# A change to a kernel

A Trainium2 kernel in raw Bass. Each change is traced through the code before it is run; then its result is given, and at the end why.

## The inputs

The reference program's inputs, by name, type and shape:

~~~text
L0_attn_x: float32 [4, 512, 256]
L0_attn_Wqkv: float32 [256, 768]
L0_attn_bqkv: float32 [768]
L0_attn_Wout: float32 [256, 256]
L0_attn_bout: float32 [256]
L0_ffn_gate_w: float32 [8, 256]
L0_ffn_gate_b: float32 [8]
L0_ffn_w1: float32 [8, 512, 256]
L0_ffn_b1: float32 [8, 512]
L0_ffn_w2: float32 [8, 256, 256]
L0_ffn_b2: float32 [8, 256]
L1_attn_Wq: float32 [256, 256]
L1_attn_bq: float32 [256]
L1_attn_Wk: float32 [128, 256]
L1_attn_bk: float32 [128]
L1_attn_Wv: float32 [128, 256]
L1_attn_bv: float32 [128]
L1_attn_Wo: float32 [256, 256]
L1_attn_bo: float32 [256]
L1_attn_rand_matrix: float32 [8, 16]
L1_ffn_W1: float32 [1024, 256]
L1_ffn_W2: float32 [256, 1024]
L1_ffn_W3: float32 [1024, 256]
~~~

## The kernel

This version passes the check below. Parts that the changes do not touch are left out, as marked.

~~~python
from contextlib import ExitStack
import numpy as np
import concourse.bass as bass
from concourse import mybir
ALU = mybir.AluOpType
ACT = mybir.ActivationFunctionType
F32 = mybir.dt.float32
F32R = mybir.dt.float32r
U32 = mybir.dt.uint32
I32 = mybir.dt.int32
AX_X = mybir.AxisListType.X
P = 128
BATCH, SEQ, D = 4, 512, 256
TOKENS = BATCH * SEQ
TILES = TOKENS // P
BATCH_P = P // BATCH
BT = SEQ // P
KC = D // P
EPS = 1e-5
E, I = 8, 256
# ... lines 21 to 23 left out
H, HD = 16, 16
# ... lines 25 to 36 left out
def f32(ap):
    return ap.bitcast(F32)
# ... lines 39 to 50 left out
class Norm:
    def __init__(self, nc, sem, g, tag, slots, rows=None):
# ... lines 53 to 58 left out
        self.xn_done = s("xn_done")
        self.turned = s("turned")
        self.hi_done = s("hi_done")
        self.lo_done = s("lo_done")
    def xn(self):
        return self.g.xn if self.rows is None else self.rows
# ... lines 65 to 84 left out
    def normalise_tiles(self, b, tiles, x_block):
        nc, g, q = self.nc, self.g, self.slot(b)
        for i in tiles:
            last = nc.vector.tensor_scalar(self.xn()[:, q, i, :], x_block(i), g.bn2[:, q, i, 0:1],
# ... lines 89 to 98 left out
    def normalise(self, dve, b, x_block):
# ... lines 100 to 103 left out
        for i in range(BT):
            last = nc.vector.tensor_scalar(self.xn()[:, q, i, :], x_block(i), g.bn2[:, q, i, 0:1],
                                           g.rstd[:, q, i:i + 1], ALU.subtract, ALU.mult)
        last.then_inc(self.xn_done, 1)
    def turn(self, pe, b, banks):
        nc, g, q = self.nc, self.g, self.slot(b)
        pe.wait_ge(self.xn_done, b + 1)
        if not isinstance(b, int) or b >= self.slots:
            pe.wait_ge(self.lo_done, b - self.slots + 1)
        for k in range(KC):
            for i in range(BT):
                last = nc.tensor.transpose(g.ps[:, banks + k, i * P:(i + 1) * P],
                                           self.xn()[:, q, i, k * P:(k + 1) * P], g.ident[:, :])
        last.then_inc(self.turned, 1)
    def high(self, act, b, banks, xt_hi):
        act.wait_ge(self.turned, b + 1)
        self.nc.scalar.activation(xt_hi, self.g.ps[:, banks:banks + KC, :], ACT.Copy) \
            .then_inc(self.hi_done, 1)
    def low(self, dve, b, banks, xt_hi, xt_lo):
        dve.wait_ge(self.hi_done, b + 1)
        self.nc.vector.tensor_tensor(xt_lo, self.g.ps[:, banks:banks + KC, :], f32(xt_hi),
                                     ALU.subtract).then_inc(self.lo_done, 1)
class Choice:
# ... lines 127 to 134 left out
    def gates(self, pe, b, bank):
        nc, g = self.nc, self.g
        pe.wait_ge(self.norm.lo_done, b + 1)
# ... lines 138 to 148 left out
    def out_of_gates(self, act, b, bank):
# ... lines 150 to 152 left out
        self.nc.scalar.activation(self.across[:, b % self.slots, :], self.g.ps[0:2 * E, bank, :], ACT.Copy) \
# ... lines 154 to 179 left out
def program(nc, ins, out):
    with ExitStack() as ctx:
        sb = lambda n, shape, dt=F32: ctx.enter_context(nc.sbuf_tensor(n, shape, dt))
        sem = lambda n: ctx.enter_context(nc.semaphore(n))
        g = Shared()
        g.ps = ctx.enter_context(nc.psum_tensor("ps", [P, 8, 512], F32))
        g.x = sb("x", [P, TILES, D])
        g.turned_dram = [nc.dram_tensor(f"x_turned{n}", (TOKENS, D), F32, kind="Internal").ap() for n in range(2)]
# ... lines 188 to 215 left out
        g.xn_dram = nc.dram_tensor("xn_rows", (TOKENS, D), F32, kind="Internal").ap()
# ... lines 217 to 235 left out
        f.xn = nc.alloc_sbuf_tensor_at("xn", [P, 2, BT, D], F32, offset=f.base)
        f.xt = [nc.alloc_sbuf_tensor_at(f"xt{q}", [P, 2, KC, SEQ], F32R, offset=f.base + (q + 1) * 8192) for q in range(2)]
# ... lines 238 to 240 left out
        f.first_norm = Norm(nc, sem, g, "had0_norm", 2, f.xn)
# ... lines 242 to 251 left out
        f.table = sb("table", [P, 2, 2, SEQ])
# ... lines 253 to 261 left out
def by_tiles(rows, b):
    return rows.rearrange("(t p) d -> p t d", p=P)[:, b * BT:(b + 1) * BT, :]
def by_sixteens(rows):
    return rows.rearrange("(p a) d -> p a d", a=TILES)
def by_heads(rows, b):
    return rows[b * SEQ:(b + 1) * SEQ, :].rearrange("(h q) d -> q h d", h=TILES)
def load_back(sp, g, b):
    for r in range(2):
        sp.dma_start(g.back[:, b, r, :, :], by_tiles(g.made_dram[r * TOKENS:(r + 1) * TOKENS, :], b)) \
# ... lines 271 to 276 left out
class Region:
    def __init__(self, nc, ctx, name, size):
        self.nc, self.name = nc, name
        self.base = self.at = nc.sbuf_base
        self.end = self.base + size
        ctx.enter_context(nc.sbuf_tensor(name, [P, size // 4], F32))
    def __call__(self, name, shape, dt=F32):
        tensor = self.nc.alloc_sbuf_tensor_at(f"{self.name}_{name}", shape, dt, offset=self.at)
        self.at += -(-4 * int(np.prod(shape[1:])) // 32) * 32
        assert self.at <= self.end, (self.name, name, self.at - self.end)
        return tensor
    def again(self):
        self.at = self.base
# ... lines 290 to 315 left out
        last = nc.vector.scalar_tensor_tensor(out=g.x[:, t, :], in0=f.back[:, b % 3, r, i, :],
                                              scalar=g.route[:, r, t:t + 1], in1=g.x[:, t, :],
                                              op0=ALU.mult, op1=ALU.add)
    last.then_inc(f.combined, 1)
def experts_stage(nc, g, ins, which, x_dram, f):
    with ExitStack() as ctx:
        tag = f"moe{which}"
        sb = lambda n, shape, dt=F32: ctx.enter_context(nc.sbuf_tensor(f"{tag}_{n}", shape, dt))
        sem = Semaphores(nc, ctx, tag)
        w = [sb(f"w{q}", [P, E, REC_W1 + REC_W2], F32R) for q in range(2)]
        if which == 0:
            across = sb("across", [2 * E, 2, SEQ])
# ... lines 328 to 359 left out
        g.xn = wide("xn", [P, BATCH, BT, D])
# ... lines 361 to 365 left out
        xt = [narrow(f"xt{q}", [P, 2, KC, SEQ], F32R) for q in range(2)]
# ... lines 367 to 396 left out
        xn_stored = sem("xn_stored")
# ... lines 398 to 409 left out
        else:
            jobs = [(flat(had_r[:, :, :]), later[:, 0:2 * P], flat(ins["had"]))]
            for at in (slice(0, HC // 2), slice(HC // 2, HC)):
                jobs.append((flat(part[0][:, at, :]), flat(part[1][:, at, :]), flat(ins["w2"][:, at, :])))
# ... lines 414 to 424 left out
        def _(sp):
# ... lines 426 to 442 left out
            if which == 0:
# ... lines 444 to 450 left out
                for b in range(BATCH):
                    sp.wait_ge(norm.xn_done, b + 1)
                    sp.dma_start(by_tiles(g.xn_dram[:, :], b), g.xn[:, b, :, :]).then_inc(xn_stored, 16)
# ... lines 454 to 468 left out
            for j, (hi, _, source) in enumerate(jobs):
# ... lines 470 to 478 left out
                if which == 1 and j == 1:
                    for b in range(BATCH):
                        mine = slice(b * BT, (b + 1) * BT)
                        sp.dma_start(g.x[:, mine, :], by_sixteens(g.turned_dram[0])[:, mine, :]).then_inc(x_here[b], 16)
# ... lines 483 to 498 left out
        def _(pool):
# ... lines 500 to 511 left out
            if which == 0:
                pool.wait_ge(xn_stored, 16 * BATCH)
            pool.wait_ge(index_done, 1)
            at = lambda q, n: bass.IndirectOffsetOnAxis(ap=index[:, q, n:n + 1], axis=0)
            def gather(j):
                if j >= AHEAD:
                    pool.wait_ge(x_turned, j - AHEAD + 1)
                for i in range(2):
                    nc.gpsimd.indirect_dma_start(out=xs[:, j % AHEAD, i, :], out_offset=None, in_=g.xn_dram[:, :],
                                                 in_offset=at(0, 2 * j + i)).then_inc(gathered[j % AHEAD], 16)
            def scatter(j):
                pool.wait_ge(out_done, j + 1)
                for i in range(2):
                    nc.gpsimd.indirect_dma_start(out=g.made_dram[:, :], out_offset=at(1, 2 * j + i),
# ... lines 526 to 667 left out
        def _(act):
            def high(e):
                act.wait_ge(rec_here[e], 16)
                raw = w[1 if e < E - LOADED else 0]
                nc.scalar.activation(w[0][:, e, :], f32(raw[:, e, :]), ACT.Copy).then_inc(hi_split, 1)
# ... lines 673 to 676 left out
            def high_biases():
                act.wait_ge(b2_here, 32)
                nc.scalar.activation(b2_hi[:, :], b2_src[:, :], ACT.Copy).then_inc(b_hi, 1)
                act.wait_ge(b1_turned, 1)
                nc.scalar.activation(b1_hi[:, :], Y_BANK, ACT.Copy).then_inc(b_hi, 1)
# ... lines 682 to 704 left out
            else:
# ... lines 706 to 710 left out
                nc.scalar.activation(route_rows[:, :], g.ps[0:2 * TILES, 7, 0:P], ACT.Copy, scale=0.5) \
                    .then_inc(rows_out, 1)
            def high_x(j):
# ... lines 714 to 716 left out
                nc.scalar.activation(xb[0][:, j % 2, :, :, :], x_bank(j), ACT.Copy).then_inc(xhi_done, 1)
# ... lines 718 to 722 left out
            def high_y(j):
# ... lines 724 to 726 left out
                nc.scalar.activation(yb[0][:, j % 2, :, :, :], Y_BANK, ACT.Copy).then_inc(yhi_done, 1)
            def out(j):
# ... lines 729 to 731 left out
                nc.scalar.activation(made[:, j % 2, :, :], O_BANK, ACT.Copy).then_inc(out_done, 1)
            def high_later(j):
                act.wait_ge(later_here, 16 * (j + 1))
                hi = jobs[j][0]
                nc.scalar.activation(hi, later[:, 0:hi.shape[1]], ACT.Copy).then_inc(later_hi, 1)
# ... lines 737 to 748 left out
            if which == 1:
# ... lines 750 to 752 left out
                nc.scalar.activation(g.w3[0][:, :, :], w3_raw[:, :, :], ACT.Copy).then_inc(w3_hi, 1)
                act.wait_ge(mixed, 1)
                nc.scalar.activation(flat(g.w2[0][:, :, :]), flat(g.ps[:, 4:8, :]), ACT.Copy, scale=HID ** -0.5) \
# ... lines 756 to 758 left out
        def _(dve):
# ... lines 760 to 872 left out
            if which == 0:
                dve.wait_ge(xn_stored, 16 * BATCH)
# ... lines 875 to 966 left out
def attention_stage(nc, g, ins):
    with ExitStack() as ctx:
        sb = lambda n, shape, dt=F32: ctx.enter_context(nc.sbuf_tensor(f"att_{n}", shape, dt))
        sem = Semaphores(nc, ctx, "att")
        early = Region(nc, ctx, "att_early", 2 * 3 * D * 4 + BATCH * 2 * BT * D * 4)
        b_src = early("b_src", [P, 3 * D])
        b_hi = early("b_hi", [P, 3 * D], F32R)
        early.again()
        probs = early("probs", [P, 3, 2, 1280])
        summed = early("summed", [P, BT, SEQ])
        turns = Region(nc, ctx, "att_turns", 8192)
        xn = turns("xn", [P, BT, D])
        rot = turns("rot", [P, 2, 2 * D])
        turns.again()
        g.xn = turns("after_xn", [P, 2, BT, D])
        xt = [sb(f"xt{q}", [P, KC, SEQ], F32R) for q in range(2)]
        ct = [sb(f"ct{q}", [P, KC, SEQ], F32R) for q in range(2)]
        b_row = sb("b_row", [P, 3 * D], F32R)
        bout = sb("bout", [P, D])
        rope_c = sb("rope_c", [P, BT, HD])
        rope_s = sb("rope_s", [P, BT, HD])
        mask = sb("mask", [P, SEQ])
        qk = sb("qk", [P, 2, 2 * D])
        part_b = sb("part_b", [P, 2, 2 * D])
# ... lines 991 to 998 stand in the diff
        consts, zeroed, ready, cleared = sem("consts"), sem("zeroed"), sem("ready"), sem("cleared")
        b_hi_done, b_row_done = sem("b_hi_done"), sem("b_row_done")
        combined = sem("combined")
        xn_done, xt_ps, xhi_done, xlo_done = sem("xn_done"), sem("xt_ps"), sem("xhi_done"), sem("xlo_done")
# ... lines 1003 to 1010 stand in the diff
        ct_ps, chi_done, clo_done, out_ps, x_biased, x_added = (
            sem("ct_ps"), sem("chi_done"), sem("clo_done"), sem("out_ps"), sem("x_biased"), sem("x_added"))
        x_stored = sem("x_stored")
        xn_stored = [sem(f"xn_stored{b}") for b in range(BATCH)]
        norm = Norm(nc, sem, g, "norm", BATCH)
        after = Norm(nc, sem, g, "after", 2)
        choice = Choice(nc, sem, g, after, lambda q, b: xt[q][:, :, :], qk[0:2 * E, :, :], 2)
        STEPS = 3
        WIDTH = (H // 2) * STEPS
        ALL = BATCH * WIDTH
        LAG = 7
# ... lines 1022 to 1027 stand in the diff
        def at_step(t, offset):
            return [m for m, (_, begin) in enumerate(AFTER) if begin is not None and t == begin + offset]
        block = ctx.enter_context(nc.Block())
        @block.sync
        def _(sp):
            row = lambda ap: ap.rearrange("(a n) -> a n", a=1)
            sp.dma_start(rope_c[:, :, :], ins["rope_c"]).then_inc(consts, 16)
            sp.dma_start(rope_s[:, :, :], ins["rope_s"]).then_inc(consts, 16)
            sp.dma_start(mask[:, :], ins["mask"]).then_inc(consts, 16)
            sp.dma_start(bout[:, :], row(ins["bout"]).partition_broadcast(P)).then_inc(consts, 16)
            sp.wait_ge(zeroed, 1)
            for r in (0, LO_ROW):
                sp.dma_start(b_src[r:r + 1, :], row(ins["bqkv"])).then_inc(consts, 16)
            load_back(sp, g, 1)
# ... lines 1042 to 1061 stand in the diff
        CONSTS = 16 * 6
        @block.gpsimd
        def _(pool):
            nc.gpsimd.memset(b_src[:, :], 0.0).then_inc(zeroed, 1)
            for q in range(2):
                nc.gpsimd.memset(f32(k_stack[:, q, :, :, 3 * HD:SK]), 1.0)
                nc.gpsimd.memset(f32(q_stack[:, q, :, :, 3 * HD:SK]), 0.0)
                last = nc.gpsimd.memset(v[:, q, :, :, HD:HD + 1], 1.0)
            last.then_inc(ready, 1)
            norm.rstd(pool, 0)
            pool.wait_ge(consts, CONSTS)
            def biased(b):
                pool.wait_ge(xn_done, b + 1)
                rows = g.x[:, b * BT:(b + 1) * BT, :]
                nc.gpsimd.tensor_tensor(rows, rows, bout[:, :].unsqueeze(1).to_broadcast([P, BT, D]), ALU.add) \
                    .then_inc(x_biased, 1)
            def swapped(n):
                pool.wait_ge(qk_out, n + 1)
                if n >= 2:
                    pool.wait_ge(rot_done, n - 1)
                src = qk[:, n % 2, :].rearrange("p (h s e) -> p h s e", s=2, e=HALF)
                dst = part_b[:, n % 2, :].rearrange("p (h s e) -> p h s e", s=2, e=HALF)
# ... lines 1084 to 1089 left out
            def low(n):
# ... lines 1091 to 1093 left out
                for s, (stack, hi, lo) in enumerate(((q_stack, 0, 1), (k_stack, 0, 2))):
                    last = nc.gpsimd.tensor_tensor(stack[:, b % 2, i, :, lo * HD:(lo + 1) * HD], halves[:, s, :, :],
                                                   f32(stack[:, b % 2, i, :, hi * HD:(hi + 1) * HD]), ALU.subtract)
                last.then_inc(lo_done, 1)
            def keep_causal(t):
                w, step = t // STEPS, t % STEPS
                pool.wait_ge(exp_done, 2 * t + 2)
                for j in SHIFTED[step]:
# ... lines 1102 to 1109 left out
            for t in range(ALL + LAG + 1):
                b, u = t // WIDTH, t % WIDTH
# ... lines 1112 to 1135 left out
                if t in (3 * WIDTH + 6, 3 * WIDTH + 14, ALL + 2):
                    after.rstd(pool, (3 * WIDTH + 6, 3 * WIDTH + 14, ALL + 2).index(t))
            after.rstd(pool, BATCH - 1)
        @block.tensor
        def _(pe):
            def turn_x(b, k, bank):
                pe.wait_ge(xn_done, b + 1)
                for i in range(BT):
                    last = nc.tensor.transpose(g.ps[:, bank, i * P:(i + 1) * P], xn[:, i, k * P:(k + 1) * P],
                                               g.ident[:, :])
                last.then_inc(xt_ps, 1)
            def project(b, i, bank, cols, done):
                out = g.ps[:, bank, 0:cols.stop - cols.start]
                nc.tensor.matmul(out, g.ones[:, :], b_row[:, cols], start=True, stop=False)
                steps = [(k, a, c) for k in range(KC) for a, c in ((0, 0), (0, 1), (1, 0))]
                for q, (k, a, c) in enumerate(steps):
                    last = nc.tensor.matmul(out, xt[a][:, k, i * P:(i + 1) * P], g.wqkv[c][:, k, cols],
                                            start=False, stop=(q == len(steps) - 1))
                last.then_inc(done, 1)
            def project_qk(b, i, bank):
                if i == 0:
                    pe.wait_ge(xlo_done, 2 * b + 2)
                project(b, i, bank, slice(0, 2 * D), qk_ps)
            def project_v(b, i, bank):
                project(b, i, bank, slice(2 * D, 3 * D), v_ps)
            def turn_stack(w, stack, bank, done):
                b, hp = w // PAIR, w % PAIR
                for i in range(BT):
                    flat = f32(stack[:, b % 2, i, :, :]).rearrange("p h c -> p (h c)")
# ... lines 1165 to 1186 stand in the diff
                        pe.wait_ge(max_done, 2 * t + a - 1)
# ... lines 1188 to 1201 stand in the diff
                    at, col = slice(64 * a, 64 * a + 3 * HD + 1), 0
# ... lines 1203 to 1209 stand in the diff
                b = group // 4
                if j == BT - 1:
                    pe.wait_ge(causal, 2 * STEPS * (group + 1))
                    pe.wait_ge(v_out, 4 * b + 4)
                    pe.wait_ge(sum_out, group)
                    pe.wait_ge(cleared, 1)
                for c in range(4):
                    w, a = 2 * group + c // 2, c % 2
                    h = 4 * (group % 4) + c
                    last = nc.tensor.matmul(g.ps[32 * c:32 * c + HD + 1, 7, j * P:SEQ], v[:, b % 2, j, h, :],
                                            probs[:, w % 3, a, part(j):part(j) + SEQ - j * P],
                                            start=(j == BT - 1), stop=(j == 0), skip_group_check=True)
                if j == 0:
                    last.then_inc(pv_done, 1)
            def turn_sums(b, i, bank):
                if i == 0:
                    pe.wait_ge(sum_out, 4 * b + 4)
                for q in range(4):
                    last = nc.tensor.transpose(g.ps[:, bank, q * P:(q + 1) * P], summed[:, q, i * P:(i + 1) * P],
                                               g.ident[:, :])
                last.then_inc(sum_turned, 1)
            def turn_context(b, k, bank):
# ... lines 1232 to 1245 left out
            def turn_after(m):
                if m == 0:
                    pe.wait_ge(x_added, 2 * (BATCH - 1))
                elif m == 1:
                    pe.wait_ge(max_done, 2 * ALL)
                elif m == 2:
                    pe.wait_ge(choice.gates_out, 1)
                    pe.wait_ge(choice.logits_added, 1)
                else:
                    pe.wait_ge(context_done, 4 * BATCH)
                after.turn(pe, m, bank_of(m))
            pe.wait_ge(g.back_here[0], 32)
            spin(nc, g, 0, 26)
            turn_x(0, 0, 0)
            turn_x(0, 1, 1)
            pe.wait_ge(b_row_done, 1)
            for i in range(BT):
                if i >= 2:
                    pe.wait_ge(qk_out, i - 1)
                    pe.wait_ge(v_out, i - 1)
                project_qk(0, i, 2 + i % 2)
                project_v(0, i, 5 + i % 2)
# ... lines 1268 to 1274 stand in the diff
                s, step = t // STEPS, t % STEPS
                if t == 0:
                    pe.wait_ge(xlo_done, 2)
                if t == LAG:
                    pe.wait_ge(qk_out, 4)
                if t < ALL:
                    scores(t)
                if LAG <= t < ALL + LAG:
                    shifted(t - LAG)
                if 14 <= t and (t - 14) // 6 < 4 * BATCH:
                    if (t - 14) % 6 == 0:
                        weigh((t - 14) // 6, 3)
                        weigh((t - 14) // 6, 2)
# ... lines 1288 to 1299 stand in the diff
                        pe.wait_ge(v_out, 4 * b + 4 if b == 0 else 4 * b + 3)
                        if b >= 2:
                            pe.wait_ge(x_added, 2 * (b - 2) + 1)
                        turn_x(front, 0, 5)
                    elif u == 1:
                        pe.wait_ge(v_out, 4 * b + 4)
                        if b >= 2:
                            pe.wait_ge(x_added, 2 * (b - 2) + 2)
                        turn_x(front, 1, 6)
                    elif u == 3:
                        project_qk(front, 0, 6)
                    elif u == 4:
                        project_qk(front, 1, 5)
                    elif u == 7:
                        pe.wait_ge(qk_out, 4 * front + 1)
                        project_qk(front, 2, 6)
                    elif u == 8:
                        pe.wait_ge(qk_out, 4 * front + 2)
                        project_qk(front, 3, 5)
                    elif u == 12:
                        pe.wait_ge(qk_out, 4 * front + 4)
                        project_v(front, 0, 5)
# ... lines 1322 to 1334 left out
                if 0 <= tail < BATCH - 1:
                    if u == 14:
                        if front < BATCH:
                            pe.wait_ge(v_out, 4 * front + 1)
                        else:
                            pe.wait_ge(x_added, 2 * (tail - 1) + 1)
                        turn_sums(tail, 0, 5)
                    elif u == 15:
                        if front < BATCH:
                            pe.wait_ge(v_out, 4 * front + 2)
                        else:
                            pe.wait_ge(x_added, 2 * (tail - 1) + 2)
# ... lines 1347 to 1383 left out
            pe.wait_ge(x_added, 2 * BATCH)
            spin(nc, g, 4, 6)
            pe.wait_ge(after.var_done, BATCH)
# ... lines 1387 to 1390 left out
            choice.logits_of(pe, BATCH - 1, bank_of(BATCH - 1) + 1)
        @block.scalar
        def _(act):
            def high_x(b, k, bank):
                act.wait_ge(xt_ps, 2 * b + k + 1)
                if b:
                    act.wait_ge(v_ps, 4 * b)
                nc.scalar.activation(xt[0][:, k, :], g.ps[:, bank, :], ACT.Copy).then_inc(xhi_done, 1)
            def out_qk(b, i, bank):
                n = 4 * b + i
                act.wait_ge(qk_ps, n + 1)
                if n >= 2:
                    act.wait_ge(a_done, n - 1)
                    act.wait_ge(b_done, n - 1)
                nc.scalar.activation(qk[:, n % 2, :], g.ps[:, bank, :], ACT.Copy).then_inc(qk_out, 1)
            def out_v(b, i, bank):
                act.wait_ge(v_ps, 4 * b + i + 1)
                if b >= 2:
                    act.wait_ge(pv_done, 4 * (b - 1))
                nc.scalar.activation(v[:, b % 2, i, :, 0:HD], g.ps[:, bank, 0:D].rearrange("p (h d) -> p h d", d=HD),
                                     ACT.Copy).then_inc(v_out, 1)
            def high(b, i):
# ... lines 1413 to 1434 stand in the diff
                at = part(SHIFTED[step][0])
                if step == 0 and w >= 3:
                    act.wait_ge(pv_done, (w - 3) // 2 + 1)
                for a in range(2):
                    act.wait_ge(st_ps, 2 * t + a + 1)
                    nc.scalar.activation(probs[:, w % 3, a, at:at + n], g.ps[:, 2 + a, 0:n], ACT.Exp,
                                         scale=HD ** -0.5).then_inc(exp_done, 1)
            def out_sums(group):
                act.wait_ge(pv_done, group + 1)
                if group >= 4:
                    act.wait_ge(sum_turned, 4 * (group // 4))
                nc.scalar.activation(summed[:, group % 4, :], g.ps[:, 7, :], ACT.Copy).then_inc(sum_out, 1)
            def high_context(b, k, bank):
                act.wait_ge(ct_ps, 2 * b + k + 1)
                if b:
                    act.wait_ge(out_ps, 2 * b)
                nc.scalar.activation(ct[0][:, k, :], g.ps[:, bank, :], ACT.Copy).then_inc(chi_done, 1)
            def high_after(m):
                if m == 0:
                    act.wait_ge(v_ps, 4 * BATCH)
                else:
                    act.wait_ge(choice.gates_ps, m)
                after.high(act, m, bank_of(m), xt[0][:, :, :])
            act.wait_ge(consts, CONSTS)
            nc.scalar.activation(b_hi[:, :], b_src[:, :], ACT.Copy).then_inc(b_hi_done, 1)
            high_x(0, 0, 0)
            high_x(0, 1, 1)
            act.wait_ge(ready, 1)
            out_qk(0, 0, 2)
            out_v(0, 0, 5)
            for i in range(1, BT):
                out_qk(0, i, 2 + i % 2)
# ... lines 1467 to 1481 stand in the diff
                    elif u == 2:
                        high_x(front, 1, 6)
                    elif u == 4:
                        out_qk(front, 0, 6)
                    elif u == 5:
                        out_qk(front, 1, 5)
                    elif u == 8:
                        out_qk(front, 2, 6)
                        high(front, 0)
                    elif u == 9:
                        out_qk(front, 3, 5)
                        high(front, 1)
                    elif u == 13:
                        out_v(front, 0, 5)
                        high(front, 2)
                    elif u == 14:
                        out_v(front, 1, 6)
                        high(front, 3)
                    elif u == 19:
                        out_v(front, 2, 5)
                    elif u == 22:
                        out_v(front, 3, 6)
                if 0 <= tail < BATCH - 1:
                    if u == 20:
                        high_context(tail, 0, 6)
                    elif u == 21:
                        high_context(tail, 1, 5)
                if 17 <= t and (t - 17) % 6 == 0 and (t - 17) // 6 < 4 * BATCH - 1:
# ... lines 1510 to 1515 stand in the diff
                    high_after(m)
            out_sums(4 * BATCH - 1)
            high_context(BATCH - 1, 0, 5)
            high_context(BATCH - 1, 1, 6)
            high_after(BATCH - 1)
            choice.out_of_gates(act, BATCH - 1, bank_of(BATCH - 1))
        @block.vector
        def _(dve):
            tiles = lambda b: (lambda i: g.x[:, b * BT + i, :])
            def normalise(b):
                dve.wait_ge(norm.rstd_done, b + 1)
                if b:
                    dve.wait_ge(xt_ps, 2 * b)
                for i in range(BT):
                    last = nc.vector.tensor_scalar(xn[:, i, :], g.x[:, b * BT + i, :], g.bn2[:, b, i, 0:1],
                                                   g.rstd[:, b, i:i + 1], ALU.subtract, ALU.mult)
                last.then_inc(xn_done, 1)
            def low_x(b, k, bank):
                dve.wait_ge(xhi_done, 2 * b + k + 1)
                nc.vector.tensor_tensor(xt[1][:, k, :], g.ps[:, bank, :], f32(xt[0][:, k, :]), ALU.subtract) \
                    .then_inc(xlo_done, 1)
            def rope_a(n):
                dve.wait_ge(qk_out, n + 1)
                if n >= 2:
                    dve.wait_ge(lo_done, n - 1)
                heads = lambda t: t[:, n % 2, :].rearrange("p (h d) -> p h d", d=HD)
                nc.vector.tensor_tensor(heads(rot), heads(qk),
                                        rope_c[:, n % BT, :].unsqueeze(1).to_broadcast([P, 2 * H, HD]), ALU.mult) \
                    .then_inc(a_done, 1)
            def rotate(n):
                dve.wait_ge(a_done, n + 1)
                dve.wait_ge(b_done, n + 1)
                nc.vector.tensor_tensor(rot[:, n % 2, :], rot[:, n % 2, :], part_b[:, n % 2, :], ALU.add) \
                    .then_inc(rot_done, 1)
            def out_k(w):
                dve.wait_ge(k_ps, w + 1)
                if w >= 4:
                    dve.wait_ge(st_ps, 2 * STEPS * (w - 3))
# ... lines 1554 to 1560 stand in the diff
                    for i in SCORES[step]:
# ... lines 1562 to 1568 stand in the diff
                n = 4 * b + i
                dve.wait_ge(sum_turned, n + 1)
                if b and i == 0:
                    dve.wait_ge(ct_ps, 2 * b)
                sums = g.ps[:, bank, :].rearrange("p (h e) -> p h e", e=32)
                nc.vector.reciprocal(inv_sum[:, i, :], sums[:, :, HD]).then_inc(inv_done, 1)
                dve.wait_ge(inv_done, n + 1)
                nc.vector.tensor_tensor(context[:, i, :].rearrange("p (h d) -> p h d", d=HD), sums[:, :, 0:HD],
                                        inv_sum[:, i, :].unsqueeze(2).to_broadcast([P, H, HD]), ALU.mult) \
                    .then_inc(context_done, 1)
            def low_context(b, k, bank):
                dve.wait_ge(chi_done, 2 * b + k + 1)
                nc.vector.tensor_tensor(ct[1][:, k, :], g.ps[:, bank, :], f32(ct[0][:, k, :]), ALU.subtract) \
                    .then_inc(clo_done, 1)
            def add(b, half, bank):
                dve.wait_ge(x_biased, b + 1)
                dve.wait_ge(out_ps, 2 * b + half + 1)
                rows = g.x[:, b * BT + 2 * half:b * BT + 2 * half + 2, :].rearrange("p t d -> p (t d)")
                nc.vector.tensor_tensor(rows, rows, g.ps[:, bank, :], ALU.add).then_inc(x_added, 1)
            def may_overwrite(m):
                if m == 0:
                    dve.wait_ge(xt_ps, 2 * BATCH)
                elif m == 1:
                    dve.wait_ge(lo_done, BT * BATCH)
                else:
                    dve.wait_ge(xn_stored[m - 2], 16)
                    dve.wait_ge(after.turned, m - 1)
            def after_piece(m, piece):
                if piece < BT:
                    if piece == 0:
                        dve.wait_ge(x_added, 2 * m + 2)
                    after.stats_of_tile(m, piece, tiles(m))
                elif piece == BT:
                    after.variance(dve, m, BT * (m + 1))
                elif piece == BT + 2:
                    dve.wait_ge(after.rstd_done, m + 1)
                    may_overwrite(m)
                    after.normalise_tiles(m, range(0, 2), tiles(m))
                elif piece == BT + 3:
                    after.normalise_tiles(m, range(2, BT), tiles(m)).then_inc(after.xn_done, 1)
# ... lines 1609 to 1658 left out
            for t in range(ALL + LAG + 5):
                b, u = t // WIDTH, t % WIDTH
                s, step = t // STEPS, t % STEPS
# ... lines 1662 to 1670 left out
                if step == 2 and s + 1 < BATCH * PAIR:
# ... lines 1672 to 1722 left out
                for m in at_step(t, 0):
                    after.low(dve, m, bank_of(m), xt[0][:, :, :], xt[1][:, :, :])
# ... lines 1725 to 1737 left out
            after.low(dve, BATCH - 1, bank_of(BATCH - 1), xt[0][:, :, :], xt[1][:, :, :])
            choice.choose(dve, BATCH - 1, bank_of(BATCH - 1) + 1)
def hadamard_stage(nc, g, ins, which, out, stored, f):
    with ExitStack() as ctx:
        tag = f"had{which}"
        sb = lambda n, shape, dt=F32: ctx.enter_context(nc.sbuf_tensor(f"{tag}_{n}", shape, dt))
        sem = Semaphores(nc, ctx, tag)
        g.xn, xt = f.xn, f.xt
# ... lines 1746 to 1748 left out
        sig = sb("sig", [P, 2, SEQ])
        gated = sb("gated", [P, 2, SEQ])
        y = sb("y", [P, 2, SEQ])
        yhi = sb("yhi", [P, 4, SEQ], F32R)
        ylo = sb("ylo", [P, 4, SEQ], F32R)
# ... lines 1754 to 1762 left out
        yhi_done, ylo_done, second_done, x_added = sem("yhi_done"), sem("ylo_done"), sem("second_done"), sem("x_added")
# ... lines 1764 to 1772 left out
        def _(sp):
# ... lines 1774 to 1794 left out
            if which == 1:
                rows = out.rearrange("b s d -> (b s) d")
                for m in range(BATCH):
                    sp.wait_ge(x_added, m + 1)
# ... lines 1799 to 1829 left out
        def _(pe):
            def turn(b):
                if b >= 2:
                    pe.wait_ge(x_added, b - 1)
                norm.turn(pe, b, pair(b))
            def first(n):
# ... lines 1836 to 1838 left out
                if c == 0:
                    pe.wait_ge(norm.lo_done, b + 1)
# ... lines 1841 to 1847 left out
            def second(n):
# ... lines 1849 to 1852 left out
                for i in range(BT):
                    o = g.ps[:, pair(b) + i // 2, (i % 2) * D:(i % 2 + 1) * D]
                    at = slice(i * P, (i + 1) * P)
                    for q, (a, w) in enumerate(((yhi, 0), (yhi, 1), (ylo, 0))):
                        last = nc.tensor.matmul(o, a[:, n % 4, at], g.w2[w][:, c, :],
# ... lines 1858 to 1860 left out
            def turn_ahead():
                pe.wait_ge(x_added, BATCH - 1)
                f.norm.turn(pe, 0, pair(BATCH))
            def turn_tables():
                pe.wait_ge(f.widened, 1)
                pe.wait_ge(f.norm.lo_done, 1)
# ... lines 1867 to 1885 left out
        def _(act):
# ... lines 1887 to 1891 left out
            def high(n):
# ... lines 1893 to 1895 left out
                nc.scalar.activation(yhi[:, n % 4, :], y[:, n % 2, :], ACT.Copy).then_inc(yhi_done, 1)
            sigmoid(0)
            for n in range(UNITS):
# ... lines 1899 to 1902 left out
                if which == 0 and n == UNITS - HC:
                    act.wait_ge(raw_here, 32)
                    for raw, w in zip(raws, (g.lqkv, g.lout)):
                        nc.scalar.activation(w[0][:, :, :], raw[:, :, :], ACT.Copy).then_inc(raw_hi, 1)
# ... lines 1907 to 1910 left out
                elif c == 4 and b + 1 == BATCH and which == 0:
                    act.wait_ge(v_here, 32)
                    nc.scalar.activation(v_hi[:, :], v_src[:, :], ACT.Copy).then_inc(v_hi_done, 1)
                    act.wait_ge(rope_here, 32)
                    for q in range(2):
                        last = nc.scalar.activation(
                            f.rope_wide[:, q, :, :, :],
                            f.rope[q][:, 0:BT, :].unsqueeze(2).to_broadcast([P, BT, BLOCKS, HD]), ACT.Copy)
                    last.then_inc(f.widened, 1)
                elif c == 6 and b + 1 == BATCH and which == 0:
                    act.wait_ge(f.tables_ps, 1)
                    nc.scalar.activation(f.table[:, 0, :, :], g.ps[:, pair(BATCH):pair(BATCH) + 2, :], ACT.Copy) \
                        .then_inc(f.tables_done, 1)
        @block.vector
        def _(dve):
# ... lines 1926 to 1941 left out
            def add(b):
# ... lines 1943 to 1948 left out
                last.then_inc(x_added, 1)
# ... lines 1950 to 1957 left out
            for n in range(UNITS):
# ... lines 1959 to 1976 left out
                if which == 0 and b + 1 == BATCH:
                    if c == 1:
                        dve.wait_ge(x_added, 1)
# ... lines 1980 to 1990 left out
def features_stage(nc, g, ins, f):
# ... lines 1992 to 1997 left out
    LEAD = 8
# ... lines 1999 to 2001 left out
    with ExitStack() as ctx:
        sb = lambda n, shape, dt=F32: ctx.enter_context(nc.sbuf_tensor(f"fea_{n}", shape, dt))
        sem = Semaphores(nc, ctx, "fea")
        g.xn, xt = f.xn, f.xt
# ... lines 2006 to 2008 left out
        part_c = parts("part_c", [P, 2, QK, SEQ])
        part_s = parts("part_s", [P, 2, QK, SEQ])
        parts.again()
        ct = [parts(f"ct{q}", [P, 2, KC, SEQ], F32R) for q in range(2)]
        squares = sb("squares", [P, QK, SEQ])
# ... lines 2014 to 2029 left out
        x_stored, x_turned, x_biased, x_added = sem("x_stored"), sem("x_turned"), sem("x_biased"), sem("x_added")
# ... lines 2031 to 2035 left out
        STEPS = range(-LEAD, TILES + 3)
# ... lines 2037 to 2041 left out
        def _(sp):
            sp.dma_start(by_sixteens(g.turned_dram[1]), g.x[:, :, :]).then_inc(x_stored, 16)
            sp.wait_ge(norm.xn_done, GROUPS)
            sp.wait_ge(x_stored, 16)
            for b in range(BATCH):
                sp.dma_start(g.x[b * BATCH_P:(b + 1) * BATCH_P, :, :], by_heads(g.turned_dram[1], b)) \
                    .then_inc(x_turned, 16)
        @block.gpsimd
        def _(pool):
# ... lines 2051 to 2065 left out
            for s in STEPS:
# ... lines 2067 to 2080 left out
        def _(pe):
# ... lines 2082 to 2093 left out
            def project(gr, c):
                pe.wait_ge(norm.lo_done, gr + 1)
# ... lines 2096 to 2100 left out
            def tile(t):
                gr, i = t // BT, t % BT
                at = slice(i * P, (i + 1) * P)
# ... lines 2104 to 2108 left out
                for q, (k, a, b) in enumerate(steps):
                    nc.tensor.matmul(out, xt[a][:, gr % 2, k, at], g.lqkv[b][:, k, QK * P:2 * D],
# ... lines 2111 to 2113 left out
                for c in range(QK):
                    out = g.ps[:, bank, c * ANG:(c + 1) * ANG]
                    nc.tensor.matmul(out, part_c[:, gr % 2, c, at], rand_blocks[:, 0, :], start=True, stop=False)
                    nc.tensor.matmul(out, part_s[:, gr % 2, c, at], rand_blocks[:, 1, :], start=False, stop=True)
                for c in range(QK):
                    heads = slice(N2 + c * (P // HD), N2 + (c + 1) * (P // HD))
                    last = nc.tensor.matmul(g.ps[:, bank, heads], squares[:, c, at], head_ones[:, :],
# ... lines 2121 to 2131 left out
            for s in STEPS:
# ... lines 2133 to 2154 left out
            def project_context(it):
                pe.wait_ge(ctx_lo, it + 1)
                if it >= 2:
                    pe.wait_ge(x_added, it - 1)
# ... lines 2159 to 2174 left out
        def _(act):
# ... lines 2176 to 2179 left out
            def widen(gr):
                if gr:
                    act.wait_ge(tables_ps, gr)
                for q in range(2):
                    last = nc.scalar.activation(
                        rope_wide[:, q, :, :, :],
                        rope[q][:, gr * BT:(gr + 1) * BT, :].unsqueeze(2).to_broadcast([P, BT, P // HD, HD]), ACT.Copy)
                last.then_inc(widened, 1)
            def tables(gr):
# ... lines 2189 to 2191 left out
                nc.scalar.activation(table[:, gr % 2, :, :], g.ps[:, 0:2, :], ACT.Copy).then_inc(tables_done, 1)
# ... lines 2193 to 2198 left out
            def values(t):
# ... lines 2200 to 2202 left out
                nc.scalar.activation(v[:, t % 8, :, :].rearrange("p k d -> p (k d)"),
                                     g.ps[:, 2 + t % 3, V0:V0 + HKV * HD], ACT.Copy).then_inc(v_out, 1)
# ... lines 2205 to 2212 left out
            def out_of_psum(t):
                act.wait_ge(ctx_ps, t + 1)
                nc.scalar.activation(context[:, :, t, :],
                                     g.ps[:, 5 + t % 2, 0:D].rearrange("p (h d) -> p h d", d=HD), ACT.Copy,
                                     scale=-2.0 * (H // HKV) / HD).then_inc(ctx_out, 1)
            for s in STEPS:
# ... lines 2219 to 2236 left out
            for it in range(BATCH):
# ... lines 2238 to 2240 left out
                nc.scalar.activation(ct[0][:, it % 2, :, :], g.ps[:, 2 * (it % 2):2 * (it % 2) + KC, :], ACT.Copy) \
# ... lines 2242 to 2244 left out
        def _(dve):
# ... lines 2246 to 2298 left out
            for s in STEPS:
# ... lines 2300 to 2323 left out
            def add(it):
# ... lines 2325 to 2327 left out
                nc.vector.tensor_tensor(x_block(it), x_block(it),
                                        g.ps[:, bank:bank + 2, :].rearrange("p b (t d) -> p (b t) d", d=D), ALU.add) \
                    .then_inc(x_added, 1)
            for it in range(BATCH):
# ... lines 2332 to 2336 left out
                if it == 2:
                    dve.wait_ge(x_added, 1)
# ... lines 2339 to 2343 left out
def _laid_out(a):
# ... lines 2345 to 2353 left out
    ang = np.outer(np.arange(SEQ, dtype=np.float32), inv)
# ... lines 2355 to 2358 left out
    mask = np.zeros((P, SEQ), np.float32)
    mask[:, SEQ - P:] = np.triu(np.full((P, P), MASK / HD ** -0.5, np.float32), 1)
# ... lines 2361 to 2375 left out
def kernel(**inputs):
# ... lines 2377 to 2386 left out
    out = nc.dram_tensor("out_x", (BATCH, SEQ, D), F32, kind="ExternalOutput").ap()
# ... lines 2388 to 2390 left out
~~~

## The check

Each version is built for the chip and then run in the instruction-level simulator with its race detector on. The run must end, and the outputs must be finite and agree with the reference within bounds. A version can fail by a data race, a semaphore race, a deadlock, NaN or inf, wrong values, a read of memory that it has not written, or a refusal by the build. The simulator fills memory that was never written with NaN and refuses most reads of bytes that still belong to an earlier tile.

## Change 1, to the kernel above

~~~diff
--- before.py
+++ after.py
@@ -991,8 +991,7 @@
         v = sb("v", [P, 2, BT, H, HD + 1])
         q_stack = sb("q_stack", [P, 2, BT, H, SK], F32R)
         k_stack = sb("k_stack", [P, 2, BT, H, SK], F32R)
-        q1 = sb("q1", [P, 2, SEQ], F32R)
-        q2 = sb("q2", [P, 2, SEQ], F32R)
+        qt = sb("qt", [P, 4, SEQ], F32R)
         kt = sb("kt", [P, 4, SEQ], F32R)
         inv_sum = sb("inv_sum", [P, BT, H])
         context = sb("context", [P, BT, D])
@@ -1003,8 +1002,8 @@
         qk_ps, qk_out, v_ps, v_out = sem("qk_ps"), sem("qk_out"), sem("v_ps"), sem("v_out")
         a_done, b_done, rot_done, hi_done, lo_done = (
             sem("a_done"), sem("b_done"), sem("rot_done"), sem("hi_done"), sem("lo_done"))
-        q1_ps, q1_out, k_ps, k_out, q2_ps, q2_out = (
-            sem("q1_ps"), sem("q1_out"), sem("k_ps"), sem("k_out"), sem("q2_ps"), sem("q2_out"))
+        q_ps, q_out, k_ps, k_out, shift_here = (
+            sem("q_ps"), sem("q_out"), sem("k_ps"), sem("k_out"), sem("shift_here"))
         s_ps, max_done, st_ps, exp_done, causal = sem("s_ps"), sem("max_done"), sem("st_ps"), sem("exp_done"), sem("causal")
         pv_done, sum_out, sum_turned, inv_done, context_done = (
             sem("pv_done"), sem("sum_out"), sem("sum_turned"), sem("inv_done"), sem("context_done"))
@@ -1022,6 +1021,7 @@
         SCORES = ((0, 1), (2,), (3,))
         SHIFTED = ((0,), (1,), (2, 3))
         PAIR = H // 2
+        CARRY = 2
         part = lambda j: sum((BT - a) * P for a in range(j))
         AFTER = ((5, ALL + 1), (0, ALL + 3), (5, ALL + 6), (2, None))
         bank_of = lambda m: AFTER[m][0]
@@ -1042,20 +1042,23 @@
             for b in range(2, BATCH):
                 sp.wait_ge(g.back_here[b - 2], 32)
                 load_back(sp, g, b)
+            def place_shift(w):
+                sp.wait_ge(q_out, w + CARRY + 1)
+                for a in range(2):
+                    at = 64 * a + 3 * HD
+                    sp.dma_start(f32(qt[at:at + 1, w % 4, :]), f32(qt[at + 1:at + 2, (w + CARRY) % 4, :])) \
+                        .then_inc(shift_here, 16)
             def store_x(b):
                 sp.wait_ge(x_added, 2 * b + 2)
                 sp.dma_start(by_tiles(g.turned_dram[0], b), g.x[:, b * BT:(b + 1) * BT, :]).then_inc(x_stored, 16)
             def store_xn(b):
                 sp.wait_ge(after.xn_done, b + 1)
                 sp.dma_start(by_tiles(g.xn_dram[:, :], b), g.xn[:, b % 2, :, :]).then_inc(xn_stored[b], 16)
-            store_x(0)
-            store_x(1)
-            store_xn(0)
-            store_xn(1)
-            store_x(2)
-            store_xn(2)
-            store_x(3)
-            store_xn(3)
+            for w in range(BATCH * PAIR):
+                place_shift(w)
+            for b in range(2, BATCH):
+                store_x(b)
+                store_xn(b)
             sp.wait_ge(x_stored, 16 * BATCH)
             for b in range(BATCH):
                 sp.wait_ge(xn_stored[b], 16)
@@ -1165,22 +1168,22 @@
                     last = nc.tensor.transpose(g.ps[:, bank, i * P:(i + 1) * P], flat[:, hp * P:(hp + 1) * P],
                                                g.ident[:, :])
                 last.then_inc(done, 1)
-            def turn_q1(w):
-                pe.wait_ge(lo_done, 4 * (w // PAIR) + 4)
-                if w >= 3:
-                    pe.wait_ge(q2_out, w - 2)
-                turn_stack(w, q_stack, 4, q1_ps)
+            def turn_q(w):
+                pe.wait_ge(lo_done, 4 * min(w // PAIR + 1, BATCH))
+                if w:
+                    pe.wait_ge(k_out, min(w, BATCH * PAIR))
+                if w >= CARRY:
+                    pe.wait_ge(max_done, 2 * STEPS * (w - CARRY + 1))
+                if w > BATCH * PAIR:
+                    pe.wait_ge(q_out, w)
+                turn_stack(w, q_stack, 4, q_ps)
             def turn_k(w):
-                pe.wait_ge(q1_out, w + 1)
+                pe.wait_ge(q_out, w + 1)
                 turn_stack(w, k_stack, 4, k_ps)
-            def turn_q2(w):
-                pe.wait_ge(max_done, 2 * STEPS * (w + 1))
-                pe.wait_ge(k_out, min(w + 3, BATCH * PAIR))
-                turn_stack(w, q_stack, 4, q2_ps)
             def scores(t):
                 w, step = t // STEPS, t % STEPS
                 if step == 0:
-                    pe.wait_ge(q1_out, w + 1)
+                    pe.wait_ge(q_out, w + 1)
                     pe.wait_ge(k_out, w + 1)
                 for a in range(2):
                     if t:
@@ -1188,14 +1191,14 @@
                     at, col = slice(64 * a, 64 * a + 3 * HD), 0
                     for i in SCORES[step]:
                         n = (i + 1) * P
-                        last = nc.tensor.matmul(g.ps[:, a, col:col + n], q1[at, w % 2, i * P:n], kt[at, w % 4, 0:n],
+                        last = nc.tensor.matmul(g.ps[:, a, col:col + n], qt[at, w % 4, i * P:n], kt[at, w % 4, 0:n],
                                                 start=True, stop=True)
                         col += n
                     last.then_inc(s_ps, 1)
             def shifted(t):
                 w, step = t // STEPS, t % STEPS
                 if step == 0:
-                    pe.wait_ge(q2_out, w + 1)
+                    pe.wait_ge(shift_here, 32 * (w + 1))
                 for a in range(2):
                     if t:
                         pe.wait_ge(exp_done, 2 * t + a - 1)
@@ -1203,7 +1206,7 @@
                     for j in SHIFTED[step]:
                         n = SEQ - j * P
                         last = nc.tensor.matmul(g.ps[:, 2 + a, col:col + n], kt[at, w % 4, j * P:(j + 1) * P],
-                                                q2[at, w % 2, j * P:SEQ], start=True, stop=True)
+                                                qt[at, w % 4, j * P:SEQ], start=True, stop=True)
                         col += n
                     last.then_inc(st_ps, 1)
             def weigh(group, j):
@@ -1268,7 +1271,7 @@
             for i in (2, 3):
                 pe.wait_ge(lo_done, i)
                 spin(nc, g, 0, 10)
-            turn_q1(0)
+            turn_q(0)
             turn_k(0)
             for t in range(ALL + LAG + 5):
                 b, u = t // WIDTH, t % WIDTH
@@ -1288,12 +1291,10 @@
                     elif (t - 14) % 6 == 1:
                         weigh((t - 14) // 6, 1)
                         weigh((t - 14) // 6, 0)
-                if step == 0 and s + 1 < BATCH * PAIR:
-                    turn_q1(s + 1)
+                if step == 0 and s + 1 < BATCH * PAIR + CARRY:
+                    turn_q(s + 1)
                 elif step == 1 and s + 1 < BATCH * PAIR:
                     turn_k(s + 1)
-                elif step == 2 and 1 <= s <= BATCH * PAIR:
-                    turn_q2(s - 1)
                 front, tail = b + 1, b - 1
                 if front < BATCH:
                     if u == 0:
@@ -1413,22 +1414,26 @@
                 n = 4 * b + i
                 act.wait_ge(rot_done, n + 1)
                 if b >= 2:
-                    act.wait_ge(q2_ps, PAIR * (b - 1))
+                    act.wait_ge(q_ps, PAIR * (b - 1))
+                    act.wait_ge(k_ps, PAIR * (b - 1))
                 halves = rot[:, n % 2, :].rearrange("p (s h d) -> p s h d", s=2, d=HD)
                 cols = lambda stack: stack[:, b % 2, i, :, :].rearrange("p h (c d) -> p h c d", d=HD)
                 twice = lambda s: halves[:, s, :, :].unsqueeze(2).to_broadcast([P, H, 2, HD])
                 nc.scalar.activation(cols(q_stack)[:, :, 0:3:2, :], twice(0), ACT.Copy)
                 nc.scalar.activation(cols(k_stack)[:, :, 0:2, :], twice(1), ACT.Copy).then_inc(hi_done, 1)
-            def out_q1(w):
-                act.wait_ge(q1_ps, w + 1)
-                if w >= 2:
-                    act.wait_ge(s_ps, 2 * STEPS * (w - 1))
-                nc.scalar.activation(q1[:, w % 2, :], g.ps[:, 4, :], ACT.Copy).then_inc(q1_out, 1)
-            def out_q2(w):
-                act.wait_ge(q2_ps, w + 1)
-                if w >= 2:
-                    act.wait_ge(st_ps, 2 * STEPS * (w - 1))
-                nc.scalar.activation(q2[:, w % 2, :], g.ps[:, 4, :], ACT.Copy).then_inc(q2_out, 1)
+            def out_q(w):
+                act.wait_ge(q_ps, w + 1)
+                if w >= 4:
+                    act.wait_ge(st_ps, 2 * STEPS * (w - 3))
+                nc.scalar.activation(qt[:, w % 4, :], g.ps[:, 4, :], ACT.Copy).then_inc(q_out, 1)
+            def store_x(b):
+                act.wait_ge(x_added, 2 * b + 2)
+                nc.scalar.dma_start(by_tiles(g.turned_dram[0], b), g.x[:, b * BT:(b + 1) * BT, :]).then_inc(x_stored, 16)
+            def store_xn(b):
+                act.wait_ge(after.xn_done, b + 1)
+                nc.scalar.dma_start(by_tiles(g.xn_dram[:, :], b), g.xn[:, b % 2, :, :]).then_inc(xn_stored[b], 16)
+            BESIDE = {2 * WIDTH + 2: (store_x, 0), 3 * WIDTH + 2: (store_x, 1), 3 * WIDTH + 11: (store_xn, 0),
+                      3 * WIDTH + 20: (store_xn, 1)}
             def exponentials(t):
                 w, step = t // STEPS, t % STEPS
                 n = sum(SEQ - j * P for j in SHIFTED[step])
@@ -1467,15 +1472,13 @@
                 out_v(0, i, 5 + i % 2)
                 high(0, i - 1)
             high(0, BT - 1)
-            out_q1(0)
+            out_q(0)
             for t in range(ALL + LAG + 5):
                 b, u = t // WIDTH, t % WIDTH
                 s, step = t // STEPS, t % STEPS
                 front, tail = b + 1, b - 1
-                if step == 0 and 2 <= s < BATCH * PAIR + 2:
-                    out_q2(s - 2)
-                elif step == 1 and s + 1 < BATCH * PAIR:
-                    out_q1(s + 1)
+                if step == 1 and s + 1 < BATCH * PAIR + CARRY:
+                    out_q(s + 1)
                 if front < BATCH:
                     if u == 1:
                         high_x(front, 0, 5)
@@ -1510,6 +1513,9 @@
                     out_sums((t - 17) // 6)
                 if LAG <= t < ALL + LAG:
                     exponentials(t - LAG)
+                if t in BESIDE:
+                    store, batch = BESIDE[t]
+                    store(batch)
                 for m in at_step(t, 2):
                     choice.out_of_gates(act, m, bank_of(m))
                 for m in at_step(t, 0):
@@ -1554,7 +1560,7 @@
                 nc.vector.tensor_copy(kt[:, w % 4, :], g.ps[:, 4, :]).then_inc(k_out, 1)
             def maxima(t):
                 w, step = t // STEPS, t % STEPS
-                b, hp = w // PAIR, w % PAIR
+                b, hp = (w + CARRY) // PAIR, (w + CARRY) % PAIR
                 for a in range(2):
                     dve.wait_ge(s_ps, 2 * t + a + 1)
                     col = 0
@@ -1562,7 +1568,7 @@
                         n = (i + 1) * P
                         last = nc.vector.tensor_tensor_reduce(
                             g.ps[:, a, col:col + n], g.ps[:, a, col:col + n], mask[:, SEQ - n:SEQ],
-                            -1.0, 3.0e38, ALU.add, ALU.min, q_stack[:, b % 2, i, 2 * hp + a, 3 * HD:3 * HD + 1])
+                            -1.0, 3.0e38, ALU.add, ALU.min, q_stack[:, b % 2, i, 2 * hp + a, 3 * HD + 1:3 * HD + 2])
                         col += n
                     last.then_inc(max_done, 1)
             def normalise_sums(b, i, bank):
~~~

### Trace

1. The diff, hunk by hunk.
 - Buffers: `q1` and `q2`, each [P, 2, SEQ], become `qt` [P, 4, SEQ].
 - Semaphores: `q1_*` and `q2_*` become `q_ps`, `q_out` and `shift_here`.
 - `CARRY = 2`.
 - SP: `place_shift(w)` copies one partition row of `qt` twice per pair; the stores of batches 0 and 1 leave SP.
 - PE: `turn_q` replaces `turn_q1` and `turn_q2`, bank 4; `scores` and `shifted` read `qt`, and `shifted` waits on `shift_here`.
 - PE loop: `turn_q(s + 1)` runs to pair 33, and the step-2 turn goes.
 - ACT: `high` waits on `q_ps` and `k_ps`; `out_q` is new; two `store_x` and two `store_xn` DMAs are issued from ACT at the `BESIDE` steps.
 - DVE: `maxima(w)` writes column 3*HD+1 = 49 of pair w+2 instead of column 48 of pair w.

2. Space and values. `qt` takes 4*512*4 = 8192 bytes per partition, as `q1` and `q2` did together. Two heads fill 128 columns, so SK is 64. The memset `q_stack[..., 3 * HD:SK]` puts 0.0 in columns 48 to 63, and the k side holds 1.0. After the transpose of pair w+2, the negated maxima of pair w stand in rows 49 and 113 of `qt[(w + 2) % 4]`. The DMA moves them to rows 48 and 112 of `qt[w % 4]`. `shifted` reads `slice(64 * a, 64 * a + 49)`, which includes row 48 and leaves out row 49. `scores` stops at row 47. The arithmetic is right.

3. Is column 49 written before its transpose? `turn_q(w)` waits `max_done >= 6*(w-1)`, which covers `maxima` of pairs 0 to w-2. For w=2 that is 6, for w=33 it is 192, the last maxima. `scores(3s)` already waits up to `2*t` = 6s, and `turn_q(s+1)` asks the same 6s. Pairs 0 and 1 keep the memset zero in column 49, and no DMA reads it. Pairs 32 and 33 have b=4, slot 0, heads 0 to 3, on both the DVE and PE sides. `high` and `low` write columns 0 to 47 only, so they do not meet this column. This closes.

4. Bank 4. `turn_q(w)` waits `k_out >= min(w, 32)`, so `turn_k(w-1)` has been evacuated. For w=33 it waits `q_out >= 33`, so `out_q(32)` is done. `turn_k(w)` waits `q_out >= w+1`. At w=1 `scores(0)` has already asked `k_out` 1. Closed. `high(b)` for b=2 waits 8 on both semaphores, which covers pairs 0 to 7 of slot 0.

5. Reuse of `qt`. `out_q(w)` for w>=4 waits `st_ps >= 6*(w-3)`, the end of `shifted` for pair w-4. At w=4, ACT t=10, it needs 6, which `shifted(2)` gives at PE t=9. At w=33, t=97, it needs 180, pair 29, whose last step runs at PE t=96. No cycle appears. The DMA's source slot for pair w is overwritten by `out_q(w+6)`, after `shifted` of pair w+2, whose wait on `shift_here` is meant to cover the DMAs up to w+2. So this protection, and the write of row 48 itself, rest on `shift_here` meaning what it says.

6. Does `shift_here >= 32*(w+1)` show that the two DMAs of pair w have landed? Each `place_shift` issues two DMAs, each `.then_inc(shift_here, 16)`, and SP waits only `q_out >= w + CARRY + 1`. The question is whether `place_shift(w+1)` can be in flight while `place_shift(w)` still is.
 - `place_shift(w+1)` is issued at `q_out >= w+4`, that is after `out_q(w+3)`.
 - `out_q(w+3)` waits `q_ps >= w+4` and `st_ps >= 6*w`, so only `shifted` of pair w-1 is behind it; this shows `place_shift(w-1)` done at most.
 - `turn_q(w+3)` is issued at PE t = 3*(w+2) = 3w+6. `shifted(3w)`, the first that waits for `place_shift(w)`, is issued at t = 3w+7.
 With w=4: `turn_q(7)` at t=18 waits `max_done` 36 and `k_out` 7, neither of which needs `place_shift(4)`. `out_q(7)` waits `st_ps` 24, pair 3. SP may then issue `place_shift(5)`. PE's wait `shift_here >= 160` comes at t=19.

7. The same trip in counts. Before pair 4 the value is 128. The four DMAs of pairs 4 and 5 can add up to 64. Value 160 can come from 16+16 of pair 4, or from part of pair 4 and part of pair 5. The Trainium skill's DMA page says that two DMAs in flight on one semaphore can meet a count before the earlier one has landed, that completion is not FIFO per issuing engine, and that on HWDGE unused engines' increments are posted at once. Issue order on SP therefore closes nothing. The usual gap of three steps makes the early DMA likely to be done, but no wait orders it. The other waits on shared DMA counts printed in this stage ask the full sum: `CONSTS` = 96, `x_stored` = 64, `g.back_here[b]` = 32; `xn_stored` is one semaphore per batch. `shift_here` is different, as its waits are intermediate.

8. Trips at the ends. For w=0, `place_shift(1)` needs `q_out` 4, from `out_q(3)`, which has no `st_ps` wait, so even `place_shift(0)` is unordered with it; `place_shift(2)` needs `out_q(4)` with `st_ps` 6, so pair 0 has passed by then. For w=31 the wait is 1024, the full sum of 64 DMAs, and is sound. So every wait but the last is ambiguous.

9. ACT stores. `store_x(0)` at t=50 waits `x_added` 2, which PE itself asks at t=49. `store_xn(0)` at t=83 waits `after.xn_done` 1; Pool issues its `rstd` at t=78, but the DVE lines that place the normalise are left out. `may_overwrite(2)` reads `xn_stored[0]`, which ACT's DMA now raises. `x_stored` takes increments from two queues, but its wait asks all 64. SP puts all `place_shift` before `store_x(2)`; `place_shift(31)` needs `q_out` 34, and `out_q(33)` is issued at t=97, so SP goes on.

10. Weighing. Values, bank 4, slots and the printed order of waits hold. The one open place is `shift_here`: increments of pair w+1 can satisfy the wait meant for pair w, on all trips but the last. A consequent race on row 48 of `qt` would follow from the same gap, but the ambiguous wait is the direct fault. The forecast is a semaphore race, with some doubt whether the detector treats DMAs of one queue as ordered.

Verdict before the run: it fails with a semaphore race (chance of passing: 17 in 100).

### Result

The version failed with a semaphore race.

~~~text
SemaphoreRace: PE (I-5036) waits for semaphore $128 att_shift_here >= 32, which can be met by SP (I-4323) (incremented it to 16), SP (I-4324) (incremented it to 32) and also by SP (I-4324) (incremented it to 32), SP (I-4326) (incremented it to 48): on hardware the wait may pass after either.
~~~

## Trying a fix

Steps 6 to 8 found this fault. The PE wait `att_shift_here >= 32` is pair 0's: I-4323 and I-4324 are likely its two DMAs, and I-4326, which makes 48, the first of pair 1, issued with no wait for pair 0's completion.

~~~diff
--- before.py
+++ after.py
@@ -1004,5 +1004,5 @@
             sem("a_done"), sem("b_done"), sem("rot_done"), sem("hi_done"), sem("lo_done"))
         q_ps, q_out, k_ps, k_out, shift_here = (
-            sem("q_ps"), sem("q_out"), sem("k_ps"), sem("k_out"), sem("shift_here"))
+            sem("q_ps"), sem("q_out"), sem("k_ps"), sem("k_out"), [sem(f"shift_here{q}") for q in range(2)])
         s_ps, max_done, st_ps, exp_done, causal = sem("s_ps"), sem("max_done"), sem("st_ps"), sem("exp_done"), sem("causal")
         pv_done, sum_out, sum_turned, inv_done, context_done = (
@@ -1048,5 +1048,5 @@
                     at = 64 * a + 3 * HD
                     sp.dma_start(f32(qt[at:at + 1, w % 4, :]), f32(qt[at + 1:at + 2, (w + CARRY) % 4, :])) \
-                        .then_inc(shift_here, 16)
+                        .then_inc(shift_here[w % 2], 16)
             def store_x(b):
                 sp.wait_ge(x_added, 2 * b + 2)
@@ -1199,5 +1199,5 @@
                 w, step = t // STEPS, t % STEPS
                 if step == 0:
-                    pe.wait_ge(shift_here, 32 * (w + 1))
+                    pe.wait_ge(shift_here[w % 2], 32 * (w // 2 + 1))
                 for a in range(2):
                     if t:
~~~

Each wait now asks the full sum of its parity's DMAs so far. `place_shift(w + 2)` needs `q_out` w+5, so `out_q(w + 4)`, which waits `st_ps >= 6 * (w + 1)`, behind PE's wait for pair w; two semaphores therefore suffice. The stage holds six semaphores here, as before the change. The remaining risk is a second fault at the ACT stores, whose matching DVE lines are left out. Chance of passing: 84 in 100.

The patched version passed the check.

The check passed, which bears out that two semaphores by parity order every wait on the shifts; the patched version was not run on a chip. The patch cures the fault. It adds no wait, so the shifts of pairs w and w+1 may still overlap, and gives up only one more semaphore. The printed code shows no other place to mend. The risk named at the ACT stores did not show.

## Why change 1 failed

The Trainium skill's DMA page supplies the rule: two DMAs in flight on one semaphore can meet a count before the earlier has landed, and completion is not FIFO per issuing engine. Before the change `shifted` waited on `q2_out`, which ACT raised by one per pair, in its own order. A chip would be exposed too: `shifted` could read row 48 or 112 before the shift arrives (not run).

The trace in hindsight. The deciding steps are 6 and 8, and both hold. The result settles the doubt in step 10: the detector does not take increments from two DMAs of one queue as ordered. The consequent race on row 48, also named there, is not in the message.

The patched version keeps the new slots, the column-49 write and the ACT stores, so steps 2 to 5 stand as far as the simulator shows. Step 9 left the DVE placement of the normalise open, on left-out lines; the pass shows no fault there.

To carry over. When a change adds DMAs that count on one semaphore with a wait at each intermediate total, check that the next group cannot be issued until the wait on the previous group has passed, or until every increment which that wait counts has arrived; issue order on one queue provides neither. Where groups may overlap, as here, give those that can be in flight together separate semaphores.
